# A change to a kernel

A Trainium2 kernel in raw Bass. Each change is traced through the code before it is run; then its result is given, and at the end why.

## The inputs

From the reference program:

~~~python
kernel_name = 'mk_decoder_preln_d1_seqx_r8_6e1b73'
~~~

The reference program's inputs, by name, type and shape:

~~~text
x: float32 [8, 128, 512]
ctx_4096: float32 [8, 128, 512]
itok_BxS2_0_2047: int32 [8, 128]
L0_attn_Wq_down: float32 [512, 64]
L0_attn_Wq_up: float32 [64, 512]
L0_attn_Wq_rope: float32 [512, 8192]
L0_attn_Wkv_down: float32 [512, 64]
L0_attn_Wk_up: float32 [64, 512]
L0_attn_Wv_up: float32 [64, 512]
L0_attn_Wk_rope: float32 [512, 64]
L0_attn_Wo: float32 [512, 512]
L0_xattn_Wq: float32 [512, 512]
L0_xattn_Wk: float32 [512, 128]
L0_xattn_Wv: float32 [512, 128]
L0_xattn_Wo: float32 [512, 512]
L0_ffn_gate_w: float32 [8, 512]
L0_ffn_base_w: float32 [512, 512]
L0_ffn_base_b: float32 [512]
L0_ffn_lora_A: float32 [8, 16, 512]
L0_ffn_lora_B: float32 [8, 512, 16]
~~~

## The kernel

This version passes the check below. Parts that the changes do not touch are left out, as marked.

~~~python
import math
from collections import namedtuple
from contextlib import ExitStack
import concourse.bass as bass
from concourse import mybir
F32 = mybir.dt.float32
F16 = mybir.dt.float16
I32 = mybir.dt.int32
ALU = mybir.AluOpType
ACT = mybir.ActivationFunctionType
AX = mybir.AxisListType
P = 128
B, S, DM = 8, 128, 512
TOK = B * S
KT = DM // P
HALF = TOK // 2
EPS = 1e-5
WS = 256.0
H, HD, RD, LAT = 128, 4, 64, 64
GH = 4
NG = H // GH
HT = H // KT
GW = GH * RD
CR = 3 * HD
CROW = RD
MROW = RD + GH * CR
MS = 16.0
PSC = 64.0
ATT_SCALE = float(HD + RD) ** -0.5
VC = HD + 1
XH, NKV, XD_, THETA = 32, 8, 16, 10000.0
REP = XH // NKV
HF = XD_ // 2
XT_H = P // XD_
XS = float(XD_) ** -0.5
XVC = XD_ + 1
KW = NKV * XD_
XROW = P // 2
X3 = 3 * XD_
UQ, UC = XT_H // 2, XT_H // 2 + XT_H // REP
NU = B * KT
TWO_PI = (6.28125, 0.0019340515136718750, 1.2556659146e-06)
MAGIC = 1.5 * 2 ** 23
E, R, SCALING = 8, 16, 2.0
# ... lines 45 to 51 stand in the diff
Job = namedtuple("Job", "g t n r p s k w")
def job(h):
    if h < LATE:
        g, t, k = h // 2, h % 2, h // 2 % 2
    else:
        g = G0 + h - LATE if h < TURN else NG - 1 - (h - TURN)
        t, k = h // TURN, (0, 2, 1, 3)[h % 4]
    return Job(g, t, h, h // 2, h // 2 % 2, h % 2, k, g % 2)
def ago(g, par, t, d):
    if isinstance(g, int):
        return job(2 * g + t - d) if 0 <= 2 * g + t - d < NH else None
    back = (d - t + 1) // 2
    r, p, t = (g - back if back else g), (par + back) % 2, (t - d) % 2
    return Job(r, t, 2 * r + t, r, p, t, p, p)
def later(n, first):
    return not isinstance(n, int) or n >= first
BY_DVE = range(LATE - 3, TURN - 4)
def pool_lows(n, b):
    return 4 * n + b + 1 - (sum((m, 3) <= (n, b) for m in BY_DVE) if isinstance(n, int) else 0)
def dve_lows(n):
    return sum(m <= n for m in BY_DVE)
def shares(h):
    return [(T, h - (16 * T + 26)) for T in range(KT - 1) if 0 <= h - (16 * T + 26) < B]
def build(nc, x, ctxT, pos, wdkr, wup, wqr, wo, xwq, xwkv, xwo, bw, ag, lb, bb, out):
    es = ExitStack()
    with es:
        def sem(name):
            return es.enter_context(nc.semaphore(name))
        top = [(nc.sbuf_base + 63) // 64 * 64]
        size = {F32: 4, F16: 2, I32: 4}
        def sb(name, shape, dt=F32):
            n = size[dt]
            for s in shape[1:]:
# ... lines 85 to 125 left out
        before = sb("before", [P, E, E])
# ... lines 127 to 132 left out
        W16 = sb("W16", [P, 2, 2, KT, GW], F16)
        Wh, Wl = W16[:, :, 0], W16[:, :, 1]
# ... lines 135 to 184 left out
        xvz = sb("xvz", [P, B, NKV, 32])
# ... lines 186 to 233 left out
        OD = nc.dram_tensor("head_outputs", [NG, GH * VC, GH, B, S], F32, kind="Internal").ap()
        WD = nc.dram_tensor("wqr_parts", [LG, P, 2, KT, GW], F16, kind="Internal").ap()
# ... lines 236 to 246 left out
        s_ws = sem("w_split")
        s_vg = sem("vg_ready")
        s_q, s_qh, s_ql = sem("q_ready"), sem("q_high"), sem("q_low")
# ... lines 250 to 261 left out
        s_wst, s_wr = sem("w_stored"), sem("w_back")
# ... lines 263 to 277 left out
        s_xvz, s_ow, s_bk = sem("xv_zeros"), sem("xo_copied"), sem("xo_turned")
# ... lines 279 to 291 left out
        FIRST, LAST = -2 * KT, (B + 3) * KT - 3
# ... lines 293 to 316 left out
        def looped(eng, half, first, last):
            with eng.Fori(0, (last - first + 1) // 2) as i:
                for g, par in ((2 * i + first, 1), (2 * i + first + 1, 0)):
                    for t in range(2):
                        half(g, par, t)
        def spelled(half, first, last):
            for g in range(first, last + 1):
                for t in range(2):
                    half(g, g % 2, t)
        def reached(g, first, behind=0):
            return not isinstance(g, int) or first <= g < NG + behind
        @block.sync
        def _(sp):
# ... lines 330 to 347 left out
            def contents(g, par):
                if not isinstance(g, int) or g >= 2:
                    sp.wait_ge(s_b, 8 * (g - 1))
                for j in range(GH):
                    r = CROW + CR * j
                    sp.dma_start(QC[r:r + CR, par, :, j, :], YD[bass.ds(g * GH + j, 1)].rearrange("h r k -> (h r) k")
                                 ).then_inc(s_y[par], 16)
                sp.dma_start(KC[CROW:MROW, par, :], XD[bass.ds(g * GH, GH)].rearrange("h r k -> (h r) k")
                             ).then_inc(s_y[par], 16)
            def late_contents(j):
                sp.wait_ge(s_b, 4 * (j.n - 3))
                sl = slice(j.t * HALF, (j.t + 1) * HALF)
                for i in range(GH):
                    r = CROW + CR * i
                    sp.dma_start(QC[r:r + CR, j.p, j.s, i, :], YD[j.g * GH + i, :, sl]).then_inc(s_yl[j.n % 4], 16)
                if j.k >= 2:
                    sp.wait_ge(s_kc, 4)
                sp.dma_start(kc(j.k)[CROW:MROW, sl], XD[j.g * GH:(j.g + 1) * GH, :, sl].rearrange("h r k -> (h r) k")
                             ).then_inc(s_yl[j.n % 4], 16)
            def q_again(j):
                sp.wait_ge(s_qh, 4 * j.n + 4)
                sp.dma_start(QS[RD:P, j.p, j.s], QC[0:RD, j.p, j.s]).then_inc(s_qd[j.s], 16)
            def maxima(j):
                sp.wait_ge(s_me, j.n + 1)
                sp.dma_start(QC[MROW:MROW + 1, j.p, j.s], mT[:, j.s, :]).then_inc(s_md[j.s], 16)
            def outputs(j):
                sp.wait_ge(s_oe, j.n + 1)
                for b in range(4):
                    sp.dma_start(OD[bass.ds(j.g, 1), :, :, 4 * j.t + b, :].rearrange("a r j q -> (a r) j q"),
                                 OS[32 * b:32 * b + GH * VC, j.s, :]).then_inc(s_od[j.s], 16)
            def w_in(g, par):
                sp.dma_start(Wraw[:, par], wqr[bass.ds(g, 1)].rearrange("a p k n -> (a p) k n")).then_inc(s_w[par], 16)
            def half(g, par, t):
                J = lambda d: ago(g, par, t, d)
                if J(2):
# ... lines 383 to 389 stand in the diff
                if J(4):
# ... lines 391 to 408 stand in the diff
                sl = slice(x0 * S, x1 * S)
                sums = src[:, VC * j + HD:VC * (j + 1), j, sl].to_broadcast([QG, HD, (x1 - x0) * S])
                sp.dma_start(U[rows, T, sl], src[:, VC * j:VC * j + HD, j, sl]).then_inc(done, 16)
                sp.dma_start(SU[rows, sl], sums).then_inc(done, 16)
            def quarter(T, j):
                for t in range(2):
                    sp.wait_ge(s_od[t], 64 * (T + 1) * QG)
                if T >= 1:
                    sp.wait_ge(s_un, B * T)
                gather(T, j, 0, B, s_ud[T])
            def half_quarter(t, j):
                for s in range(2):
                    sp.wait_ge(s_od[s], 64 * (NG if t else (TURN + 1 - s) // 2))
                sp.wait_ge(s_un, B * (KT - 2) + B // 2 * (t + 1))
                gather(KT - 1, j, t * B // 2, (t + 1) * B // 2, s_ue if t else s_ud[KT - 1])
            store(0)
            sp.wait_ge(s_yx[0], 16 * 6)
            sp.wait_ge(s_zero, 3)
            contents(0, 0)
            sp.wait_ge(s_ws, 1)
            sp.dma_start(Wraw[:, 0], wqr[2]).then_inc(s_w[0], 16)
            contents(1, 1)
            store(1)
            store(2)
            q_again(job(0))
            spelled(half, 1, 1)
            store(3)
            spelled(half, 2, 2)
            sp.wait_ge(s_yx[3], 16 * 6)
            sp.wait_ge(s_vl, B)
            for g, (t, d, done) in enumerate(((wo_sb, wo, s_wo), (wx_raw, xwq, s_wx), (xwo_sb, xwo, s_ffn), (bw_raw, bw, s_ffn))):
                spelled(half, 3 + g, 3 + g)
                sp.dma_start(t[:], d).then_inc(done, 16)
            for T in range(1, KT):
                sp.wait_ge(s_yx[T], 16 * 6)
            for T in range(KT - 1):
                looped(sp, half, 8 * T + (5 if T else 7), 8 * T + 8)
# ... lines 446 to 451 stand in the diff
            maxima(job(NH - 2))
# ... lines 453 to 462 stand in the diff
            outputs(job(NH - 1))
            for j in range(GH):
                half_quarter(1, j)
            def x_maxima(u):
                sp.wait_ge(s_xme, u + 1)
                for h in range(2):
                    row = XROW * h + X3
                    sp.dma_start(KQ[row:row + 1, u % 4, 0:UQ, :], xmT[REP * h:REP * (h + 1), u % 2, :]).then_inc(s_xmd[u % 2], 16)
            def result(b):
                sp.wait_ge(s_x3, b + 1)
                sp.dma_start(out[b], xs[:, b, :]).then_inc(s_out, 16)
            for u in range(NU):
                x_maxima(u)
                if u % KT == KT - 1 and u // KT >= 3:
                    result(u // KT - 3)
            for b in range(B - 3, B):
                result(b)
            sp.wait_ge(s_out, 16 * B)
        @block.gpsimd
        def _(pool):
            nc.gpsimd.memset(ident[:], 0.0).then_inc(s_pch, 1)
            pool.wait_ge(s_pch, 1)
            nc.gpsimd.affine_select(out=ident[:], in_=ident[:], compare_op=ALU.not_equal, fill=1.0,
                                    base=0, pattern=[[-1, P]], channel_multiplier=1).then_inc(s_id, 1)
            nc.gpsimd.memset(power[:], -0.5)
            nc.gpsimd.memset(xv[:, :, :, XD_], 1.0)
            nc.gpsimd.memset(wscale[:], WS)
            for i in range(HF):
                nc.gpsimd.memset(invf[:, i:i + 1], 1.0 / THETA ** (2 * i / XD_))
            nc.gpsimd.memset(before[:], 1.0).then_inc(s_con, 1)
            pool.wait_ge(s_con, 1)
            nc.gpsimd.affine_select(out=before[:], in_=before[:], compare_op=ALU.is_gt, fill=0.0, base=0,
                                    pattern=[[1, E], [-1, E]], channel_multiplier=0).then_inc(s_con, 1)
# ... lines 496 to 506 left out
            def high(g, par):
                if not isinstance(g, int) or g >= 2:
                    pool.wait_ge(s_q, 4 * (g - 1))
                pool.wait_ge(s_w[par], 8 * (g - par) + 16)
                nc.gpsimd.tensor_tensor(Wh[:, par], Wraw[:, par], wscale[:].to_broadcast([P, KT, GW]), ALU.mult).then_inc(s_pch, 1)
            def rest(g, par):
# ... lines 513 to 515 left out
                nc.gpsimd.tensor_tensor(Wl[:, par], Wraw[:, par], Wh[:, par], ALU.subtract).then_inc(s_ws, 1)
            def values(g, par):
                if not isinstance(g, int) or g >= 2:
# ... lines 519 to 528 left out
            def p_low(j):
                for b in range(3 if isinstance(j.n, int) and j.n in BY_DVE else 4):
                    pool.wait_ge(s_ph, 4 * j.n + b + 1)
                    nc.gpsimd.tensor_tensor(Pl[:, 4 * j.s + b], PR[:, b], Ph[:, 4 * j.s + b], ALU.subtract).then_inc(s_pl, 1)
            def late_rest(g):
                par, n = g % 2, g - G0
# ... lines 535 to 552 left out
            rest(1, 1)
            pool.wait_ge(s_kvl, 1)
            nc.gpsimd.memset(V[:, 0, :, :, HD], 1.0)
            nc.gpsimd.memset(V[:, 1, :, :, HD], 0.0).then_inc(s_zero, 1)
            pool.wait_ge(s_vl, B)
            pool.wait_ge(s_zero, 4)
            values(0, 0)
            pool.wait_ge(s_vg, 1)
            nc.gpsimd.memset(KC2[96:P], MS).then_inc(s_zero, 1)
            pool.wait_ge(s_zero, 5)
            for i in range(2):
                nc.gpsimd.tensor_copy(KC2[0:RD, i, :], KS[0:RD, :]).then_inc(s_kc, 1)
            pool.wait_ge(s_kc, 4)
            def half(g, par, t):
                J = lambda d: ago(g, par, t, d)
                if t == 0:
                    high(g + 1, 1 - par)
                if J(3):
                    if t == 0:
                        p_low(J(3))
                if t == 0:
                    rest(g + 1, 1 - par)
                    if reached(g, 2):
                        values(g - 1, 1 - par)
                if t == 1:
                    p_low(J(3))
            spelled(half, 1, 2)
            looped(pool, half, 3, G0 - 1)
            for h in range(LATE, NH):
                p_low(job(h - 3))
                if h < TURN - 1:
                    late_rest(job(h).g + 1)
                if h == LATE:
# ... lines 586 to 598 stand in the diff
            pool.wait_ge(s_q, 2 * NH)
            nc.gpsimd.memset(kst[:, :, :, :, X3], MS).then_inc(s_kx, 1)
            for n in range(NH - 3, NH):
                p_low(job(n))
            pool.wait_ge(s_kx, 2)
            def inverse(n, b):
                if 0 <= b < B:
                    pool.wait_ge(n_var[n], b + 1)
                    nc.gpsimd.tensor_tensor(rstd[:, n, b:b + 1], rstd[:, n, b:b + 1], power[:], ALU.pow).then_inc(n_sd[n], 1)
            for u in range(FIRST, LAST):
                b, r = (u + 1) // KT, (u + 1) % KT
                if r == 0 and 0 <= b - 2 < B:
                    v = b - 2
                    if v == 0:
                        pool.wait_ge(s_ffn, 80)
                    pool.wait_ge(n_xn[2], v + 1)
                    nc.gpsimd.tensor_tensor(xs[:, v, :], xs[:, v, :], bias[:], ALU.add).then_inc(s_xb, 1)
                if r == 1 and 0 <= b + 1 < B:
                    v = b + 1
                    pool.wait_ge(s_xqp, v + 1)
                    if v == 0:
                        pool.wait_ge(s_b, 4 * NH)
                    if v >= 2:
                        pool.wait_ge(s_xt, KT * (v - 1))
                    q, t = (w.rearrange("p (h d) -> p h d", d=XD_) for w in (qr[:], rt[:, 0]))
                    part = [qst[:, v % 2, :, XD_ * i:XD_ * (i + 1)] for i in range(3)]
                    t1 = rt[:, 1].rearrange("p (h d) -> p h d", d=XD_)
                    nc.gpsimd.tensor_tensor(part[0], t, t1, ALU.add).then_inc(s_qst, 1)
                    nc.gpsimd.tensor_tensor(part[1], t, t1, ALU.add)
                    pool.wait_ge(s_qst, v + 1)
                    pool.wait_ge(s_xqa, v + 1)
                    nc.gpsimd.tensor_tensor(part[2], q, part[0], ALU.subtract).then_inc(s_xqr, 1)
                if r == 2:
# ... lines 632 to 646 left out
        def _(act):
            act.wait_ge(s_wd, 16)
            nc.scalar.activation(wd_h[:], wd_raw[:], ACT.Copy, scale=WS).then_inc(s_wdh, 1)
            def q_high(j, c):
                if c == 0 and later(j.n, 4):
                    act.wait_ge(s_b, 4 * (j.n - 3))
                act.wait_ge(s_q, 2 * j.n + c + 1)
# ... lines 654 to 712 left out
            def exps(j, b):
                act.wait_ge(s_b, 4 * j.n + b + 1)
                if isinstance(j.n, int) and j.n - 1 in BY_DVE and b == 3:
                    act.wait_ge(s_dl, dve_lows(j.n - 1))
                elif later(j.n, 1):
# ... lines 718 to 725 left out
            def late_high(g):
                par = g % 2
                act.wait_ge(s_w[par], 16 * (g // 2 + 1))
                act.wait_ge(s_q, 2 * (LATE + g - 1 - G0))
                if g == NG - 1:
                    act.wait_ge(s_wst, 16)
                nc.scalar.activation(Wh[:, par], Wraw[:, par], ACT.Copy, scale=WS).then_inc(s_wa, 1)
            def half(g, par, t):
# ... lines 734 to 736 left out
                if isinstance(g, int) and LATE <= 2 * g + t < TURN - 1:
# ... lines 738 to 745 left out
            spelled(half, 1, 2)
            looped(act, half, 3, G0 - 1)
            spelled(half, G0, NG - 1)
# ... lines 749 to 754 left out
            act.wait_ge(s_q, 2 * NH)
# ... lines 756 to 789 left out
            for u in range(FIRST, LAST):
# ... lines 791 to 832 left out
        def _(dve):
# ... lines 834 to 855 left out
            def x_stats(half):
                batches = range(half * B // 2, (half + 1) * B // 2)
# ... lines 858 to 951 left out
            def half(g, par, t):
                J = lambda d: ago(g, par, t, d)
                h = 2 * g + t if isinstance(g, int) else None
# ... lines 955 to 957 left out
                    o_out(J(4))
                if h == 2:
                    max_out(job(0))
                if h is not None and 22 <= h < 26:
                    angles(h - 22)
                for b in range(4):
                    row_max(J(1), b)
                    if b == 1 and h is not None:
                        for piece in shares(h):
                            inverse_sums(*piece)
                    if b == 2 and h is not None and h - 3 in BY_DVE:
                        p_low(J(3))
                q_low(J(0), 0)
                if h is not None:
                    for piece in shares(h):
                        apply_sums(*piece)
                max_out(J(1))
            def inverse_sums(T, b):
                sl = slice(b * S, (b + 1) * S)
                dve.wait_ge(s_ud[T], 32 * GH)
                chain[0] += 1
                nc.vector.reciprocal(SU[:, sl], SU[:, sl]).then_inc(s_dch, 1)
            def apply_sums(T, b):
                sl = slice(b * S, (b + 1) * S)
                dve.wait_ge(s_dch, chain[0])
                nc.vector.tensor_tensor(U[:, T, sl], U[:, T, sl], SU[:, sl], ALU.mult).then_inc(s_un, 1)
            def normalise(T, b):
                sl = slice(b * S, (b + 1) * S)
                dve.wait_ge(*((s_ud[T], 32 * GH) if T < KT - 1 or b < B // 2 else (s_ue, 32 * GH)))
                link(nc.vector.reciprocal(SU[:, sl], SU[:, sl]))
                nc.vector.tensor_tensor(U[:, T, sl], U[:, T, sl], SU[:, sl], ALU.mult).then_inc(s_un, 1)
            spelled(half, 1, 2)
            looped(dve, half, 3, 10)
            spelled(half, 11, 16)
            looped(dve, half, 17, 20)
            spelled(half, 21, 24)
            looped(dve, half, 25, G0 - 1)
            spelled(half, G0, NG - 1)
            def k_rope(half):
                b0 = half * B // 2
                nb = slice(b0, b0 + B // 2)
                if half:
                    dve.wait_ge(s_kvr, 1)
                    dve.wait_ge(s_xqr, 2)
                krt = rt[:].rearrange("p a (b n) -> p a b n", b=B // 2)
                k = krc[:, nb].rearrange("p b h (a f) -> p b (h a) f", a=2)
                pair = krc[:, nb].rearrange("p b h (a f) -> p b h a f", a=2)
                t = krt[:, 0].rearrange("p b (h f) -> p b h f", f=HF)
                turned = krt[:, 1].rearrange("p b (h a f) -> p b h a f", a=2, f=HF)
                nc.vector.tensor_tensor(t, k, cosk[:, nb, None, :].to_broadcast([P, B // 2, 2 * NKV, HF]), ALU.mult)
                for a in range(2):
                    last = nc.vector.tensor_tensor(turned[:, :, :, a, :], pair[:, :, :, 1 - a, :],
                                                   sink[:, nb, a, None, :].to_broadcast([P, B // 2, NKV, HF]), ALU.mult)
                link(last)
                nc.vector.tensor_tensor(krc[:, nb].rearrange("p b h d -> p b (h d)"), krt[:, 0], krt[:, 1], ALU.add
                                        ).then_inc(s_kvr, 1)
            def split_low(n):
                l, w, h = ((Wxl, wx_raw, Wxh), (wol, xwo_sb, woh), (bwl, bw_raw, bwh), (agl, ag_raw, agh))[n]
                dve.wait_ge(s_xh, n + 1)
                nc.vector.scalar_tensor_tensor(l[:], w[:], WS, h[:], ALU.mult, ALU.subtract).then_inc(s_xl, 1)
            def rope_factors():
                dve.wait_ge(s_sc, 1)
                for co, si, f in ((cosq, sinq, XS / WS), (cosk, sink, 1.0)):
                    nc.vector.tensor_scalar(co[:], sincos[:, 1], f, None, ALU.mult)
                    nc.vector.tensor_scalar(si[:, :, 0, :], sincos[:, 0], -f, None, ALU.mult)
                    last = nc.vector.tensor_scalar(si[:, :, 1, :], sincos[:, 0], f, None, ALU.mult)
                link(last)
            def norm_stats(n, b):
                if 0 <= b < B:
                    if n == 1:
                        dve.wait_ge(s_x1, b + 1)
                    link(nc.vector.bn_stats(stats[:, n, :], xs[:, b, :]))
                    link(nc.vector.bn_aggr(mv[:, n, b, :], stats[:, n, :]))
                    nc.vector.tensor_scalar(rstd[:, n, b:b + 1], mv[:, n, b, 1:2], EPS, None, ALU.add).then_inc(n_var[n], 1)
# ... lines 1032 to 1050 left out
            def x_outputs(u):
# ... lines 1052 to 1059 left out
                for i in range(2):
                    last = nc.vector.tensor_tensor(to[:, :, i], o[:, i, :, :, 0:XD_],
                                                   by[:, :, i, :, None].to_broadcast([P, 2, 2, XD_]), ALU.mult)
                last.then_inc(s_xon, 1)
                dve.wait_ge(s_xon, u + 1)
            def gate_first(b):
                dve.wait_ge(s_ge, b + 1)
                lg = low[:, b % 2, E * R:AG]
                link(nc.vector.tensor_reduce(mx[:], lg, AX.X, ALU.max))
                nc.vector.tensor_scalar(ex[:], lg, mx[:], None, ALU.subtract).then_inc(s_gx, 1)
                one, other = lg[:, :, None].to_broadcast([P, E, E]), lg[:, None, :].to_broadcast([P, E, E])
                nc.vector.tensor_tensor(gt[:], other, one, ALU.is_gt)
                link(nc.vector.tensor_tensor(eq[:], other, one, ALU.is_equal))
                link(nc.vector.tensor_tensor(eq[:], eq[:], before[:], ALU.mult))
                link(nc.vector.tensor_tensor(gt[:], gt[:], eq[:], ALU.add))
                link(nc.vector.tensor_reduce(rank[:], gt[:], AX.X, ALU.add))
            def gate_last(b):
                dve.wait_ge(s_gy, b + 1)
                link(nc.vector.scalar_tensor_tensor(ex[:], rank[:], 1.5, ex[:], ALU.is_lt, ALU.mult))
                link(nc.vector.tensor_reduce(mx[:], ex[:], AX.X, ALU.add))
                link(nc.vector.reciprocal(mx[:], mx[:]))
                link(nc.vector.tensor_scalar(ex[:], ex[:], mx[:], SCALING, ALU.mult, ALU.mult))
                l = low[:, b % 2, 0:E * R].rearrange("p (e r) -> p e r", r=R)
                nc.vector.tensor_tensor(l, l, ex[:, :, None].to_broadcast([P, E, R]), ALU.mult).then_inc(s_lw, 1)
                dve.wait_ge(s_lw, b + 1)
            def x1(v):
                dve.wait_ge(s_o1, v + 1)
                nc.vector.tensor_tensor(xs[:, v, :], xs[:, v, :], PS[:, o1_bank(v), :], ALU.add).then_inc(s_x1, 1)
            o_out(job(NH - 4))
            q_low(job(NH - 1), 1)
            for b in range(4):
                row_max(job(NH - 1), b)
            normalise(KT - 2, 6)
            max_out(job(NH - 1))
            normalise(KT - 2, 7)
# ... lines 1095 to 1100 stand in the diff
            for u in range(FIRST, LAST):
                b, r = (u + 1) // KT, (u + 1) % KT
                if r == 1:
                    norm_low(2, b - 2, bF[0])
                    if 0 <= b - 3 < B:
                        v = b - 3
                        dve.wait_ge(s_f, v + 1)
                        dve.wait_ge(s_xb, v + 1)
                        nc.vector.scalar_tensor_tensor(xs[:, v, :], PS[:, base_bank(v), :], 1 / WS, xs[:, v, :],
                                                       ALU.mult, ALU.add).then_inc(s_x3, 1)
                if r == 2 and 0 <= b - 1 < B:
                    v = b - 1
                    dve.wait_ge(s_oT, v + 1)
                    nc.vector.tensor_tensor(O2l[:, v % 2], PS[:, bF[0], :].rearrange("p (k s) -> p k s", k=KT),
                                            O2h[:, v % 2], ALU.subtract).then_inc(s_oTl, 1)
                if r == 3:
                    norm_low(1, b + 2, bF[0])
                if 0 <= u + 2 < NU:
                    x_max(2 * u + 4)
                    x_max(2 * u + 5)
                if r == 3:
                    if 0 <= b - 1 < B:
                        v = b - 1
                        dve.wait_ge(s_o2, v + 1)
                        nc.vector.scalar_tensor_tensor(xs[:, v, :], PS[:, bF[1], :], 1 / WS, xs[:, v, :],
                                                       ALU.mult, ALU.add).then_inc(s_x2, 1)
                        dve.wait_ge(s_x2, v + 1)
                if 0 <= u - 1 < NU:
                    x_outputs(u - 1)
                if r == 0:
                    norm_rows(2, b - 2)
                    if 0 <= b + 1 < B:
                        v = b + 1
                        dve.wait_ge(s_xq, v + 1)
                        if v >= 1:
                            dve.wait_ge(s_xqr, v)
                        rope(PS[:, bF[0], :], rt, XH, v, cosq, sinq).then_inc(s_xqp, 1)
                        dve.wait_ge(s_xqp, v + 1)
                        if v == 0:
                            dve.wait_ge(s_b, 4 * NH)
                        nc.vector.tensor_tensor(qr[:], rt[:, 0], rt[:, 1], ALU.add).then_inc(s_xqa, 1)
                if r == 1:
                    norm_stats(1, b + 2)
                if r == 2:
                    norm_rows(1, b + 2)
                    if 0 <= b - 2 < B:
                        gate_first(b - 2)
                if r == 3:
                    if b - 1 == B - 1:
                        norm_stats(2, b - 1)
                    if 0 <= b - 2 < B:
# ... lines 1152 to 1159 stand in the diff
                if u == FIRST + 2:
                    normalise(KT - 1, 2)
                    o_out(job(NH - 1))
                if u == FIRST + 3:
                    normalise(KT - 1, 3)
                    x1(2)
                if u == FIRST + 4:
                    x1(3)
                if u == -1:
                    for v in range(B // 2, EARLY):
                        normalise(KT - 1, v)
                    for v in range(B // 2, EARLY):
                        x1(v)
                if u in (1, 2, 3):
                    split_low(u)
                if u in (1, 3):
                    normalise(KT - 1, 6 + u // 2)
                if u == 2:
                    k_rope(1)
                if u in O1_AT:
                    x1(O1_AT[u])
        @block.tensor
        def _(pe):
            mm = nc.tensor.matmul
            def parts(bank, xh, xl, wh, wl, c0, c1, start=True, stop=True):
                for k in range(KT):
                    for n, (xt, wt) in enumerate([(xh, wh), (xh, wl), (xl, wh)]):
                        last = mm(PS[:, bank, 0:c1 - c0], xt[:, k], wt[:, k, c0:c1],
                                  start=(start and k == 0 and n == 0), stop=(stop and k == KT - 1 and n == 2))
                return last
            pe.wait_ge(s_id, 1)
            for b in range(B):
                pe.wait_ge(n_xn[0], b + 1)
                if b >= 4:
                    pe.wait_ge(n_tl[0], b - 3)
                for k in range(KT):
                    last = nc.tensor.transpose(PS[:, bT[b % 4], k * S:(k + 1) * S], xn[:, b, k * P:(k + 1) * P], ident[:])
                last.then_inc(n_tp[0], 1)
            pe.wait_ge(s_wds, 1)
            down = [(wd_h, XTh), (wd_h, XTl), (wd_l, XTh)]
            for t in range(2):
                pe.wait_ge(n_tl[0], 4 * (t + 1))
                for k in range(KT):
                    for n, (wt, xt) in enumerate(down):
                        last = mm(PS[:, 2 + t, :], wt[:, k, 0:2 * LAT], xt[:, k, t * HALF:(t + 1) * HALF],
                                  start=(k == 0 and n == 0), stop=(k == KT - 1 and n == 2))
                last.then_inc(s_c, 1)
            def bank_read(kind, n):
                last, i = seated(kind, n)
                pe.wait_ge({"u": s_ul, "kv": s_kvo, "v": s_vl}[last], i + 1)
            def up_content(i):
                T, w, t, bank = up_item(i)
                if i < 4:
                    pe.wait_ge(s_cl, i + 1)
                else:
                    bank_read("u", i)
                for n, wt in enumerate((up_h, up_l)):
                    last = mm(PS[:, bank, :], wt[:, w, T * P:(T + 1) * P], CS[:, w, t * HALF:(t + 1) * HALF],
                              start=(n == 0), stop=(n == 1))
                last.then_inc(s_u, 1)
            products = sorted(((k, n) for k in range(KT) for n in range(3)), key=lambda x: x[1] == 2)
            def project(j, c, q):
                sl = slice(j.t * HALF, (j.t + 1) * HALF)
                split = isinstance(j.n, int) and LATE < j.n < TURN
# ... lines 1224 to 1231 stand in the diff
                        pe.wait_ge(s_ql, 4 * j.n + 2 * (c - 1))
                for i in range(3 * q, 3 * q + 3):
                    k, n = products[i]
                    if split and i == 2 * KT:
                        pe.wait_ge(s_wp, 2 * (j.g - G0) - 1 + c)
                    wt, xt = ((Wh, XTh), (Wh, XTl), (Wl, XTh))[n]
                    last = mm(PS[:, bQ[c], :], wt[:, j.w, k, c * P:(c + 1) * P], xt[:, k, sl],
                              start=(i == 0), stop=(i == 3 * KT - 1))
                if q == KT - 1:
                    last.then_inc(s_q, 1)
            pe.wait_ge(s_wds, 2)
            for i in range(4):
                up_content(i)
            for k in range(KT):
                for n, (wt, xt) in enumerate(down):
                    for t in range(2):
                        last = mm(PS[RD * t:RD * (t + 1), 2 + t, :], wt[:, k, 2 * LAT:], xt[:, k, t * HALF:(t + 1) * HALF],
                                  start=(k == 0 and n == 0), stop=(k == KT - 1 and n == 2))
                        if k == KT - 1 and n == 2:
                            last.then_inc(s_c, 1)
            for c in range(4):
                for k in range(KT):
                    project(job(c // 2), c % 2, k)
                up_content(4 + 2 * c)
                up_content(5 + 2 * c)
            pe.wait_ge(s_kvl, 1)
            pe.wait_ge(s_ctl, KT)
            def rough_scores(j, i):
                b = 4 * j.t + i
                if i == 0:
                    if not later(j.n, 1):
                        pe.wait_ge(s_kc, 2)
                        pe.wait_ge(s_cl, 6)
                    if isinstance(j.n, int) and j.n >= LATE:
                        pe.wait_ge(s_yl[j.n % 4], 80 * ((j.n - LATE) // 4 + 1))
                    elif j.t == 0:
# ... lines 1268 to 1302 left out
            def weigh(j):
                if isinstance(j.n, int) and j.n in BY_DVE:
                    pe.wait_ge(s_dl, dve_lows(j.n))
                pe.wait_ge(s_pl, pool_lows(j.n, 3))
                if isinstance(j.n, int) and j.n >= LATE:
                    pe.wait_ge(s_vg, LATE // 2 + j.n - LATE + 1)
                elif j.t == 0:
# ... lines 1310 to 1317 left out
            def half(g, par, t):
                J = lambda d: ago(g, par, t, d)
                for n in range(8):
                    project(J(0), n // KT, n % KT)
                    if n == 0 and isinstance(g, int) and 2 * g + t == 2:
# ... lines 1323 to 1328 left out
                        scores(J(2), n - 3)
                    if n == 7:
                        max_turn(J(1))
                        if J(3):
                            weigh(J(3))
            def output(v, T):
                pe.wait_ge(s_un, B * T + v + 1)
                last = mm(PS[:, o1_bank(v), :], U[:, T, v * S:(v + 1) * S], wo_sb[:, T, :], start=(T == 0), stop=(T == KT - 1))
                if T == KT - 1:
                    last.then_inc(s_o1, 1)
            spelled(half, 1, 2)
            looped(pe, half, 3, G0 - 1)
            spelled(half, G0, NG - 1)
            pe.wait_ge(s_wo, 16)
            for i in range(4):
                rough_scores(job(NH - 1), i)
                if i == 0:
                    pe.wait_ge(s_ql, 4 * NH - 2)
                if i < KT - 1:
                    output(0, i)
            pe.wait_ge(s_ql, 4 * NH)
            for i in range(4):
                scores(job(NH - 2), i)
                if i < KT - 1:
                    output(1, i)
                if i == 0:
                    max_turn(job(NH - 1))
            weigh(job(NH - 3))
            pe.wait_ge(s_m, 4 * NH)
            for T in range(KT - 1):
                output(2, T)
            for i in range(4):
                scores(job(NH - 1), i)
# ... lines 1362 to 1372 stand in the diff
            last_read = {}
            def take(bank, sem, value):
                if bank in last_read:
                    pe.wait_ge(*last_read[bank])
                last_read[bank] = (sem, value)
            def turn(u):
                b, t = u // KT, u % KT
                if u >= 1:
                    pe.wait_ge(s_kq, u)
                if u >= 2:
                    pe.wait_ge(s_xme, u - 1)
                if t == 0:
                    pe.wait_ge(s_xqr, b + 1)
                q = qst[:, b % 2].rearrange("p h r -> p (h r)")
                k = kst[:, b % 2].rearrange("p h a r -> p (h a r)")
                for c in range(UC):
                    src = q[:, (t * UQ + c) * P:(t * UQ + c + 1) * P] if c < UQ else \
                        k[:, (t * (UC - UQ) + c - UQ) * P:(t * (UC - UQ) + c - UQ + 1) * P]
                    last = nc.tensor.transpose(PT16[:, c * S:(c + 1) * S], src, id16)
                last.then_inc(s_xt, 1)
            def x_rough(u):
                pe.wait_ge(s_kq, u + 1)
                if u >= 1:
                    pe.wait_ge(s_xm, 2 * u)
                for j in range(REP):
                    for h in range(2):
                        r = XROW * h
                        last = mm(PS[:, 2 + h, j * S:(j + 1) * S], KQ[r:r + X3, u % 4, j], KQ[r:r + X3, u % 4, UQ + 2 * j // REP],
                                  start=True, stop=True)
                        if j == REP - 1:
                            last.then_inc(s_s, 1)
            def x_max_turn(u):
                pe.wait_ge(s_xm, 2 * u + 2)
# ... lines 1406 to 1420 left out
            def x_weigh(u):
# ... lines 1422 to 1425 left out
                pe.wait_ge(s_xvz, 2)
                for g in range(2):
                    for h in range(2):
                        r = 32 * (2 * g + h)
                        last = mm(PS[r:r + 32, 1, 0:2 * S], xvz[:, b, 2 * t + g, :], XPT[:, u % 2, h, 2 * g * S:2 * (g + 1) * S],
# ... lines 1431 to 1446 left out
            for u in range(FIRST, LAST):
# ... lines 1448 to 1468 left out
                if r == 1:
                    if 0 <= b - 3 < B:
                        v = b - 3
                        if v < B - 2:
                            take(bF[1], s_x3, v + 1)
                            base(v)
                        pe.wait_ge(s_lT, v + 1)
                        pe.wait_ge(s_ffn, 80)
                        mm(PS[:, base_bank(v), :], lowT[:, v % 2], lb_sb[:], start=False, stop=True).then_inc(s_f, 1)
                    norm_turn(2, b - 2, bF[0])
                if r == 2:
                    if 0 <= b - 2 < B:
                        v = b - 2
                        pe.wait_ge(n_tl[2], v + 1)
                        take(bF[1], s_ge, v + 1)
                        pe.wait_ge(s_xl, 4)
                        parts(bF[1], Ah2[:, v % 2], Al2[:, v % 2], agh, agl, 0, AG).then_inc(s_lg, 1)
                        if v == B - 1:
                            base(v)
                    if 0 <= b - 1 < B:
                        v = b - 1
                        pe.wait_ge(s_xon, KT * (v + 1))
                        take(bF[0], s_oTl, v + 1)
                        for k in range(KT):
                            last = nc.tensor.transpose(PS[:, bF[0], k * S:(k + 1) * S], O2[:, v % 2, k * P:(k + 1) * P], ident[:])
                        last.then_inc(s_ot, 1)
                if r == 3:
                    if 0 <= b - 1 < B:
                        v = b - 1
                        pe.wait_ge(s_oTl, v + 1)
                        take(bF[1], s_x2, v + 1)
                        pe.wait_ge(s_xl, 2)
                        parts(bF[1], O2h[:, v % 2], O2l[:, v % 2], woh, wol, 0, DM).then_inc(s_o2, 1)
# ... lines 1502 to 1510 stand in the diff
                if u in O1_AT:
                    v = O1_AT[u]
                    pe.wait_ge(s_oe, NH)
                    take(bF[1], s_x1, v + 1)
                    for T in range(KT):
                        output(v, T)
                if 0 <= u + 2 < NU:
                    x_rough(u + 2)
                if 0 <= u + 1 < NU:
                    x_max_turn(u + 1)
                if u == -1:
                    output(4, KT - 1)
                    output(5, KT - 1)
                if u == 0:
                    pe.wait_ge(s_x1, EARLY)
                if 0 <= u < NU:
                    x_scores(u)
                if 0 <= u - 1 < NU:
                    x_weigh(u - 1)
def kernel(**inputs):
    import numpy as np
    import concourse.bacc as bacc
    from concourse.bass_utils import run_bass_kernel_spmd
    a = {k: np.asarray(v) for k, v in inputs.items()}
    rows = lambda w: np.ascontiguousarray(w.reshape(KT, P, -1).transpose(1, 0, 2))
    arrays = {
        "x": a["x"],
        "ctxT": rows(a["ctx_4096"].reshape(TOK, DM).T),
        "pos": np.ascontiguousarray(a["itok_BxS2_0_2047"].T),
        "wdkr": rows(np.concatenate([a["L0_attn_Wq_down"], a["L0_attn_Wkv_down"], a["L0_attn_Wk_rope"]], 1)),
        "wup": np.ascontiguousarray(np.stack([np.concatenate([a[f"L0_attn_W{w}_up"]] * 2, 0) for w in "qkv"], 1)),
        "wqr": np.ascontiguousarray(a["L0_attn_Wq_rope"].reshape(KT, P, NG, GW).transpose(2, 1, 0, 3)),
        "wo": rows(a["L0_attn_Wo"].reshape(KT, NG // KT, GH, HD, DM).transpose(0, 2, 1, 3, 4).reshape(DM, DM)),
# ... lines 1544 to 1557 left out
~~~

## The check

Each version is built for the chip and then run in the instruction-level simulator with its race detector on. The run must end, and the outputs must be finite and agree with the reference within bounds. A version can fail by a data race, a semaphore race, a deadlock, NaN or inf, wrong values, a read of memory that it has not written, or a refusal by the build. The simulator fills memory that was never written with NaN and refuses most reads of bytes that still belong to an earlier tile.

## Change 1, to the kernel above

~~~diff
--- before.py
+++ after.py
@@ -45,7 +45,7 @@
 AG = E * R + E
 NH = 2 * NG
 QG = NG // KT
-LG = 3
+LG = 1
 G0 = NG - LG
 LATE = NH - 2 * LG
 TURN = LATE + LG
@@ -383,7 +383,7 @@
                     maxima(J(2))
                 if t == 0 and reached(g, 2):
                     contents(g, par)
-                if t == 1:
+                if t == 1 and reached(g, 1, -2):
                     sp.wait_ge(s_ws, g + 1)
                     w_in(g + 2, par)
                 q_again(J(1))
@@ -391,18 +391,10 @@
                     outputs(J(4))
             def late_half(h):
                 maxima(job(h - 2))
-                if h == NH - 2:
-                    sp.wait_ge(s_q, 2 * h)
-                    sp.wait_ge(s_wst, 16)
-                    sp.dma_start(W16[:, G0 % 2], WD[0]).then_inc(s_wr, 16)
                 q_again(job(h - 1))
                 if h + 1 < NH:
                     late_contents(job(h + 1))
                 outputs(job(h - 4))
-                if h == LATE:
-                    sp.wait_ge(s_ws, G0 + 1)
-                    w_in(NG - 1, G0 % 2)
-                    sp.dma_start(WD[0], W16[:, G0 % 2]).then_inc(s_wst, 16)
             def gather(T, j, x0, x1, done):
                 src = OD[T * QG:(T + 1) * QG].rearrange("g r j b q -> g r j (b q)")
                 rows = slice(j * P // GH, (j + 1) * P // GH)
@@ -446,6 +438,7 @@
                 for j in range(GH):
                     spelled(half, 8 * T + 9 + j, 8 * T + 9 + j)
                     quarter(T, j)
+            spelled(half, 29, G0 - 1)
             late_contents(job(LATE))
             for h in range(LATE, NH):
                 late_half(h)
@@ -453,10 +446,10 @@
             outputs(job(NH - 4))
             q_again(job(NH - 1))
             maxima(job(NH - 1))
+            outputs(job(NH - 3))
+            outputs(job(NH - 2))
             for j in range(GH):
                 half_quarter(0, j)
-            outputs(job(NH - 3))
-            outputs(job(NH - 2))
             sp.wait_ge(s_b, 4 * NH)
             sp.dma_start(lb_sb[:], lb).then_inc(s_ffn, 16)
             sp.dma_start(bias[:], bb.to_broadcast([P, DM])).then_inc(s_ffn, 16)
@@ -586,13 +579,13 @@
                     values(G0 - 1, (G0 - 1) % 2)
                 else:
                     late_values(job(h - 1))
+                if h == LATE:
+                    nc.gpsimd.memset(xvz[:], 0.0).then_inc(s_xvz, 1)
                 if h == TURN:
-                    nc.gpsimd.memset(xvz[:], 0.0).then_inc(s_xvz, 1)
-                if h == TURN + 1:
                     pool.wait_ge(s_kvo, B)
                     pool.wait_ge(s_xvz, 1)
                     nc.gpsimd.tensor_copy(xvz[:, :, :, 0:XVC], xv[:]).then_inc(s_xvz, 1)
-                if h == TURN + 2:
+                if h == TURN:
                     pool.wait_ge(s_red, 1)
                     nc.gpsimd.tensor_copy(id16, ident[:]).then_inc(s_kx, 1)
             late_values(job(NH - 1))
@@ -1095,6 +1088,7 @@
             split_low(0)
             o_out(job(NH - 3))
             o_out(job(NH - 2))
+            rope_factors()
             normalise(KT - 1, 0)
             normalise(KT - 1, 1)
             x1(0)
@@ -1152,8 +1146,6 @@
                         gate_last(b - 2)
                     if b - 1 < B - 1:
                         norm_stats(2, b - 1)
-                if u == FIRST:
-                    rope_factors()
                 if u == FIRST + 1:
                     x1(1)
                     k_rope(0)
@@ -1224,8 +1216,6 @@
                 if q == 0:
                     if c == 0 and split:
                         pe.wait_ge(s_wa, j.g - G0)
-                    elif c == 0 and isinstance(j.n, int) and j.n == NH - 1:
-                        pe.wait_ge(s_wr, 16)
                     elif c == 0 and not (isinstance(j.n, int) and j.n >= TURN):
                         pe.wait_ge(s_ws, j.g + 1)
                     if later(j.n, 1):
@@ -1362,11 +1352,13 @@
                 if i < KT - 1:
                     output(3, i)
             weigh(job(NH - 2))
-            output(0, KT - 1)
             pe.wait_ge(s_e, 4 * NH)
             for T in range(KT - 1):
                 output(4, T)
             weigh(job(NH - 1))
+            for T in range(KT - 1):
+                output(5, T)
+            output(0, KT - 1)
             output(1, KT - 1)
             def base(v):
                 parts(base_bank(v), Ah2[:, v % 2], Al2[:, v % 2], bwh, bwl, 0, DM, stop=False)
@@ -1502,9 +1494,6 @@
                     if b - 2 == B - 2:
                         base(B - 2)
                     norm_turn(1, b + 2, bF[0])
-                if u == FIRST + 2:
-                    for T in range(KT - 1):
-                        output(5, T)
                 if u == FIRST + 3:
                     output(2, KT - 1)
                     output(3, KT - 1)
~~~

### Trace

1. The diff in order.
 - LG 3→1: NG=32 and NH=64, so G0 29→31, LATE 58→62, TURN 61→63; BY_DVE is range(59,59), empty.
 - SP `half`: `w_in` now needs g<30.
 - SP `late_half`: the WD store and reload (s_wst, s_wr, W16) are removed.
 - SP main: `spelled(half, 29, G0-1)` is added; outputs(61) and outputs(62) now precede half_quarter(0).
 - Pool: the xvz memset moves to h=62 and its copy to h=63; id16 stays at h=63.
 - DVE: rope_factors moves ahead of normalise(3,0).
 - PE `project`: the s_wr wait is removed.
 - PE tail: output(0,3) moves after weigh(63); output(5,0..2) moves before it, out of FIRST+2.

2. Do the jobs still cover everything? job(62) has g=31, t=0, k=1; job(63) has g=31, t=1, k=3. Groups 0..30 use h<62. All 64 halves appear once.

3. Weights. `w_in(g + 2, par)` runs for g=1..29, the last filling group 31 in slot 1. `high` waits `8 * (g - par) + 16` = 256 for g=31. Slot 1 holds groups 1,3,..,31, sixteen loads of 16, so 256 is reached. Pool runs `rest(g + 1)` up to g=30, so s_ws reaches 32, and project(62) waits for 32. project(63) uses the same weights and follows it on PE. `split` needs 62<n<63 and is never true, and late_high and late_rest need h<62 in the late range, so s_wa, s_wp, s_wst and s_wr have no waiter left. This closes.

4. Contents. SP runs groups 29 and 30 through `contents`, then late_contents(62) waits s_b 236 and late_contents(63) waits 240. Slot [p=1, s] was last used by n-4, whose four steps end at 4*(n-3). Each call issues five DMAs, 80 increments on s_yl[2] or s_yl[3], and rough_scores waits for 80*(0+1). Matched.

5. Values and low parts. Pool's loop to g=30 reaches values(29); the late loop does values(30) and late_values(62), and late_values(63) comes after it: 33 in all if each adds one to s_vg. weigh(63) waits 31+1+1=33. p_low runs 59 and 60 in the late loop and 61..63 after. With BY_DVE empty each adds 4, which agrees with pool_lows. The s_xvz steps keep their order, since the copy waits s_xvz≥1. The backing memory of xvz and id16 is decided in lines left out.

6. Stores and gathers. half_quarter(0) waits s_od[0] ≥ 64*((63+1)//2)=2048, which includes n=62, and s_od[1] ≥ 64*31, through n=61. Both outputs calls now precede it on SP. DVE's o_out(61) and o_out(62) precede normalise(3,0), so that gather does not wait on itself. It also waits s_un ≥ B*2+4 = 20.

7. That calls for a full count of s_un, because its DVE increments come from `shares(h)`, which acts only when h is an int: `h = 2 * g + t if isinstance(g, int) else None`. The windows are 16T+26 onward: T=0 at h=26..33, T=1 at h=42..49, T=2 at h=58..65.
 - T=0: `spelled(half, 11, 16)` is h=22..33, so all 8 pieces run.
 - T=1: `spelled(half, 21, 24)` is h=42..49, so all 8 run and s_un is 16.
 - T=2: the old `spelled(half, G0, NG - 1)` was h=58..63, pieces 0..5, with normalise(2,6) and normalise(2,7) after it, which gave 24.
 - T=2 now: `looped(dve, half, 25, G0 - 1)` covers groups 25..30, h=50..61, inside a Fori where g is symbolic and h is None. Pieces (2,0)..(2,3), due at h=58..61, are never issued. Only h=62 and h=63 are spelled, giving (2,4) and (2,5).
 Does anything else supply the four? The DVE tail prints only normalise(2,6) and (2,7), and no printed line normalises (2,0)..(2,3). So s_un is 18 after h=63 and 20 after the tail pair.

8. Consequences on PE. output(0,2) waits 17, which (2,4) meets, so it reads U[:,2,0:S] unnormalised; output(1,2) to output(3,2) wait 18..20 and pass likewise. Is that a race with the gather DMA? DVE waited s_ud[2] ≥ 128 before piece (2,4), so the gather has landed. The values are wrong but ordered.

9. The run continues. half_quarter(0) needs 20 and gets exactly 20. DVE does normalise(3,0), making 21, and normalise(3,1), making 22, then x1(0): `dve.wait_ge(s_o1, v + 1)`. PE's output(4,2) waits 16+4+1=21, met; weigh(63) follows; output(5,2) waits 22, met. Then output(0,3) waits `B * T + v + 1` = 25. s_un is 22, and its next increment is normalise(3,2), after x1(0) in DVE's queue. The only increment of s_o1 is on output(v,3), and output(0,3) is the first of those. PE waits for DVE and DVE waits for PE.

10. Can another queue break the cycle? s_un is incremented only by apply_sums and normalise, both on DVE, and s_o1 only by PE. SP cannot help: half_quarter(1) waits s_un≥24 and outputs(63) waits s_oe 64, whose o_out(63) also lies behind x1(0). The cycle holds on every schedule.

11. Remaining places. output(5,T) now runs after `pe.wait_ge(s_e, 4 * NH)` and weigh(63), earlier than before. o1_bank lies in lines left out, so whether bank 5 is free is undecided. rope_factors waits s_sc from ACT lines left out; its data goes to cosq, sinq, cosk and sink, and no printed line conflicts. PE matmuls start and complete in program order (the Trainium skill, TensorE page), so moving output(0,3) keeps its T=0..3 accumulation order.

12. Weighing. The certain fault is the missing four T=2 pieces. It first leaves unnormalised data read without any check tripping, then leaves s_un four short, and PE stops at output(0,3) for 25 against 22 while DVE stops at x1(0). No output is stored, so wrong values cannot be what is compared. A bank conflict from output(5) is only possible. The forecast is a deadlock.

Verdict before the run: it deadlocks (chance of passing: 3 in 100).

### Result

The version deadlocked.

~~~text
DeadlockException: Deadlock detected!
simulate(): machine quiescent with 40 timeline(s) still parked — deadlock:
  core 0 I-1385: parked on SemWait { wait: SyncWait { sync_type: semaphore, id: 152, ant_name: Some("o_out"), wait_mode: sem_ge_imm, wait_value: Some(64), wait_reg: None }, receive_overhead_ns: 0 }
  core 0 I-1837: parked on SemWait { wait: SyncWait { sync_type: semaphore, id: 196, ant_name: Some("var_ready1"), wait_mode: sem_ge_imm, wait_value: Some(1), wait_reg: None }, receive_overhead_ns: 35 }
  core 0 I-2588: parked on SemWait { wait: SyncWait { sync_type: semaphore, id: 205, ant_name: Some("normed_turned1"), wait_mode: sem_ge_imm, wait_value: Some(1), wait_reg: None }, receive_overhead_ns: 8 }
[cut]
~~~

## Trying a fix

Steps 7 and 9 found it: pieces (2,0) to (2,3) are lost in the DVE loop. "o_out" at 64 is likely s_oe, which o_out(job(63)) behind x1(0) completes; "var_ready1" at 1 likely needs norm_stats(1, 0). Groups 29 and 30 must be spelled.

~~~diff
--- before.py
+++ after.py
@@ -985,6 +985,6 @@
             looped(dve, half, 17, 20)
             spelled(half, 21, 24)
-            looped(dve, half, 25, G0 - 1)
-            spelled(half, G0, NG - 1)
+            looped(dve, half, 25, 28)
+            spelled(half, 29, NG - 1)
             def k_rope(half):
                 b0 = half * B // 2
~~~

The loop keeps four groups, an even count, and h=58 to 63 is spelled, so six pieces plus the tail pair bring s_un to 24. normalise(3,0) then makes the 25 that output(0,3) needs, and x1(0) can follow. The gathers for T=2 end after group 28, before these pieces. The risk is the earlier output(5,T): its bank may still have a reader. Chance of passing: 77 in 100.

The patched version passed the check.

The run confirms that the check passes with h=58 to 61 spelled again; the patched version was not run on a chip. The patch cures the fault and adds no wait beyond those that the four restored pieces carry, on `s_ud[2]` and `s_dch`. It gives up only the looping of groups 29 and 30 on DVE, and `LG = 1` stays. The readings of "o_out" and "var_ready1" rest on left-out lines and are marked likely. The bank that the forecast feared for output(5,T) raised no objection in this run.

## Why change 1 failed

The deciding rule comes from the code: in DVE's Fori over groups 25 to 30 the group is symbolic, so `h = 2 * g + t if isinstance(g, int) else None` gives None and no piece of `shares(h)` is issued. Before the change `G0 - 1` was 28, so the loop ended before h=58. A chip would hang too, because the increments are not in the program.

The trace in hindsight. The forecast of a deadlock was right. Step 7 decided it by running the `shares` windows against the Fori range; steps 9 and 10 closed the PE and DVE cycle. The unnormalised columns of step 8 have the same cause and are absent from the patched version, where counts 17 to 20 are reached by pieces (2,0) to (2,3). Step 11 left the bank for the earlier output(5,T) open, and step 5 the memory behind xvz and id16, both on lines left out; the patched version keeps the moves of output(5,T) and xvz and passed, so the simulator raised no objection there.

To carry over. When a constant moves the border between a symbolic loop and a spelled-out one, list every piece of work that is issued only for integer indices, check that its whole window stays spelled out, and recount its semaphore against the later waits.
